# A change to a kernel

A Trainium2 kernel in raw Bass. Each change is traced through the code before it is run; then its result is given, and at the end why.

## The inputs

From the reference program:

~~~python
kernel_name = 'mk_seq_postln_d1_jaxref_r8_57fcf7'
~~~

The reference program's inputs, by name, type and shape:

~~~text
L0_attn_x: float32 [8, 1024, 128]
L0_attn_W_up: float32 [128, 512]
L0_attn_conv_w: float32 [4, 256]
L0_attn_conv_b: float32 [256]
L0_attn_Wq: float32 [64, 4, 4]
L0_attn_Wk: float32 [64, 4, 4]
L0_attn_Wv: float32 [64, 4, 4]
L0_attn_W_ig: float32 [768, 4]
L0_attn_b_ig: float32 [4]
L0_attn_W_fg: float32 [768, 4]
L0_attn_b_fg: float32 [4]
L0_attn_norm_w: float32 [256]
L0_attn_skip: float32 [256]
L0_attn_W_down: float32 [256, 128]
L0_ffn_gate_w: float32 [16, 128]
L0_ffn_ws_in: float32 [128, 128]
L0_ffn_vs_in: float32 [128, 128]
L0_ffn_ws_out: float32 [128, 128]
L0_ffn_e_win: float32 [16, 128, 64]
L0_ffn_e_vin: float32 [16, 128, 64]
L0_ffn_e_wout: float32 [16, 64, 128]
~~~

## The kernel

This version passes the check below. Parts that the changes do not touch are left out, as marked.

~~~python
from contextlib import ExitStack
import concourse.bass as bass
from concourse import mybir
F32 = mybir.dt.float32
F32R = mybir.dt.float32r
BF16 = mybir.dt.bfloat16
ALU = mybir.AluOpType
ACT = mybir.ActivationFunctionType
AX = mybir.AxisListType
P = 128
EPS_MIX = 1e-6
EPS_LN = 1e-5
NEG = -1e30
def mixer_moe_block(nc, x, W_up, conv_w, conv_b, Wq, Wk, Wv, W_ig, b_ig, W_fg, b_fg, norm_w, skip,
                    W_down, gate_w, ws_in, vs_in, ws_out, e_win, e_vin, e_wout, out):
    B, S, E = x.shape
    INNER = W_up.shape[1] // 2
# ... lines 18 to 23 left out
    NX, _, HX = e_win.shape
    NJ = NX * HX // P
    TOPK = 4
    G = 512
    NC = G // P
    HALVES = S // G
    NG = B * HALVES
    CS = S // P
    R = B * NH
    QD = Wq.shape[1]
    EARLY = B // 2
    LATE = HALVES * (B - EARLY)
    assert E == P and INNER == 2 * P and DH == 64 and NH == 4 and HX == 64 and HALVES == 2
    x_g = x.rearrange("b (f k p) e -> (b f) p k e", f=HALVES, p=P)
    out_g = out.rearrange("b (f k p) e -> (b f) p k e", f=HALVES, p=P)
# ... lines 39 to 44 stand in the diff
        def sb(name, shape, dt=F32):
            return ctx.enter_context(nc.sbuf_tensor(name, shape, dt))
        def sem(name):
            return ctx.enter_context(nc.semaphore(name))
        def sems(name, *counts):
            if not counts:
                return sem(name)
            return [sems(f"{name}_{i}", *counts[1:]) for i in range(counts[0])]
        bank = [ctx.enter_context(nc.psum_tensor(f"bank{i}", [P, 512], F32)) for i in range(8)]
        ident = sb("ident", [P, P])
        block_mask = sb("block_mask", [P, P])
        center = sb("center", [P, P])
        pair_rows = sb("pair_rows", [P, NJ, P], F32R)
# ... lines 58 to 63 left out
        gate_rows = sb("gate_rows", [NX, P])
        w_gate = sb("w_gate", [P, NX])
        w_down = sb("w_down", [P, NP, E])
        in_hi = sb("in_hi", [P, 2, NJ + 1, P], F32R)
        in_lo = sb("in_lo", [P, 2, NJ + 1, P], F32R)
        ewout = sb("ewout", [P, NJ, E])
# ... lines 70 to 97 left out
        xa = sb("xa", [P, NP, G])
        silu_z = sb("silu_z", [P, NP, G])
        xT2 = sb("xT2", [P, G])
        keyT = sb("keyT", [P, NP, G])
        vals = sb("vals", [P, NC, NH, DV])
        max_b = sb("max_b", [P, NH, G])
        D = sb("D", [P, 2, 2, 2, NP, P])
        C = sb("C", [P, 2, 2, NP, P])
        inter_w = sb("inter_w", [P, NP, G])
        keys = sb("keys", [P, 2, INNER])
        qs = sb("qs", [P, NP, G])
# ... lines 109 to 134 left out
        nrm1 = sb("nrm1", [P, NC, NH])
        nrm2 = sb("nrm2", [P, NC, NH])
        var_h = sb("var_h", [P, NC, NH])
        r_h = sb("r_h", [P, NC, NH])
        half = sb("half", [P, NC * NH])
        hn = sb("hn", [P, NC, INNER])
        mixed = sb("mixed", [P, NP, G])
        y1 = sb("y1", [P, NC, E])
        st1 = sb("st1", [P, NC, 6])
        mv1 = sb("mv1", [P, NC, 2])
        ve1 = sb("ve1", [P, NC])
        rs1 = sb("rs1", [P, NC])
# ... lines 147 to 152 stand in the diff
        w_up = sb1("w_up", [P, 2 * INNER])
        qkv_block = sb1("qkv_block", [P, 3, NP, P])
        rows = sb1("rows", [8, INNER])
        v_center = sb1("v_center", [P, NP, P])
        w_up_t = sb1("w_up_t", [P, NP, P])
        up_hi = sb1("up_hi", [P, 2 * INNER], F32R)
        up_lo = sb1("up_lo", [P, 2 * INNER], F32R)
        x_hi = sb1("x_hi", [P, HALVES, G], F32R)
        x_lo = sb1("x_lo", [P, HALVES, G], F32R)
        x_in = sb1("x_in", [P, HALVES, NC, E])
        x_t = sb1("x_t", [P, HALVES, G])
        xm = sb1("xm", [P, HALVES, NP, HALO + G])
        acc = sb1("acc", [P, HALVES, NP, G])
        xact = sb1("xact", [P, HALVES, 2 * NP, G])
        in_w = sb1("in_w", [P, 2, NJ + 1, P])
        pair_f = sb1("pair_f", [P, NJ, P])
        p1.close()
        yT = sb("yT", [P, G])
        yT_hi = sb("yT_hi", [P, G], F32R)
        yT_lo = sb("yT_lo", [P, G], F32R)
        ge = sb("ge", [P, NC, NX])
        ge1 = sb("ge1", [P, NC, NX])
        top = sb("top", [P, NC, 8])
        rest = sb("rest", [P, NC, NX + TOPK])
# ... lines 177 to 184 stand in the diff
        z2 = sb("z2", [P, NC, E])
        st2 = sb("st2", [P, NC, 6])
        mv2 = sb("mv2", [P, NC, 2])
        ve2 = sb("ve2", [P, NC])
        rs2 = sb("rs2", [P, NC])
        out_sb = sb("out_sb", [P, NC, E])
        x_loaded = sems("x_loaded", HALVES)
        xt_mm = sems("xt_mm", HALVES)
        xt_out = sems("xt_out", HALVES)
        x_lo_done = sems("x_lo_done", HALVES)
        up_mm = sems("up_mm", HALVES)
        up_out = sems("up_out", HALVES)
        halo_done = sem("halo_done")
        late_tap_done = sems("late_tap_done", HALVES)
        tap_done = sems("tap_done", HALVES)
        xact_done = sems("xact_done", HALVES)
        xact_stored = sems("xact_stored", HALVES)
        xt_stored = sems("xt_stored", HALVES)
        gate_x_mm = sems("gate_x_mm", HALVES)
        gate_mm = sems("gate_mm", HALVES)
# ... lines 205 to 223 left out
        key_mm, key_out = sems("key_mm", NP), sems("key_out", NP)
        val_mm, val_out = sems("val_mm", 2), sems("val_out", 2)
        qs_done = sem("qs_done")
        skip_done = sem("skip_done")
        score_mm, C_done = sems("score_mm", 2, 2), sems("C_done", 2, 2)
        keytok_mm, keytok_out = sems("keytok_mm", 2), sems("keytok_out", 2)
        u_mm, u_out = sems("u_mm", NC), sems("u_out", NC)
        upd_mm, kept_done, state_done = sems("upd_mm", NC), sems("kept_done", NC), sems("state_done", NC)
        sq_done, ssq_done = sem("sq_done"), sem("ssq_done")
        nrm_done = sems("nrm_done", 4)
        rh_done = sem("rh_done")
        hn_done = sem("hn_done")
        hnT_mm, mixed_done, hs_done = sems("hnT_mm", NP), sems("mixed_done", NP), sems("hs_done", NP)
        down_mm = sem("down_mm")
        y1_done, st1_done, mv1_done, ve1_done = sem("y1_done"), sem("st1_done"), sem("mv1_done"), sem("ve1_done")
        rs1_done = sem("rs1_done")
        Y_done = sem("Y_done")
        yT_mm, yT_out = sem("yT_mm"), sem("yT_out")
        yT_hi_done, yT_lo_done = sem("yT_hi_done"), sem("yT_lo_done")
        logit_mm, ge_done = sem("logit_mm"), sem("ge_done")
        route = sem("route")
        combT_mm, combT_out = sem("combT_mm"), sem("combT_out")
# ... lines 246 to 251 stand in the diff
        out_done = sem("out_done")
        def nth(g, per, i):
            return g * per + i + 1
        def alone(eng):
            eng.sem_inc(waited, 1)
        def groups(eng, mix, ffn, ready):
            for g in range(SCAN_GROUPS):
                mix(g, g - 1 if g else None, g % HALVES)
            ready()
            with eng.Fori(SCAN_GROUPS, NG - 2, HALVES) as g:
                mix(g, g - 1, 1)
                mix(g + 1, g, 0)
            mix(NG - 1, NG - 2, 1)
            ffn(NG - 1)
# ... lines 266 to 270 left out
        def taps_by(b, n):
            if isinstance(b, int) and b >= EARLY:
# ... lines 273 to 278 left out
        def prev(eng, s, g, per=1):
            if isinstance(g, int) and g == 0:
                return
            eng.wait_ge(s, g * per)
# ... lines 283 to 285 left out
        def _(sp):
# ... lines 287 to 292 left out
            load(rows[0:TAPS, :], conv_w, vec_in)
            for i, v in ((VB, conv_b), (VN, norm_w), (VS, skip), (VS + 1, skip)):
                load(rows[i:i + 1, :], v.rearrange("(a n) -> a n", a=1), vec_in)
# ... lines 296 to 302 left out
            load(b_i[:], b_ig.rearrange("(h a) -> h a", a=1).partition_broadcast(NC * B), mixer_w_in)
            load(b_f[:], b_fg.rearrange("(h a) -> h a", a=1).partition_broadcast(NC * B), mixer_w_in)
            load(w_down[:], W_down.rearrange("(s p) e -> p s e", p=P), mixer_w_in)
            assert n[0] == MIXER_DMAS, n[0]
            ffn_loads = [(ewout[:], e_wout.rearrange("(j t) h d -> (t h) j d", t=P // HX)), (wsout[:], ws_out)]
            for m, (w, w_shared) in enumerate(((e_win, ws_in), (e_vin, vs_in))):
                ffn_loads += [(in_w[:, m, 1:].rearrange("p j (t h) -> p (j t) h", h=HX), w.rearrange("e d h -> d e h")),
# ... lines 310 to 314 left out
            def phase1(b):
                first, last = isinstance(b, int) and b == 0, isinstance(b, int) and b == B - 1
                for f in range(HALVES):
                    if not last:
                        sp.wait_ge(xt_mm[f], b + 1)
                        sp.dma_start(x_in[:, f], x_g[HALVES * b + HALVES + f]).then_inc(x_loaded[f], 16)
                    if isinstance(b, int) and HALVES * b + f < FFN_DMAS:
# ... lines 322 to 349 left out
            def load_max(g):
                sp.dma_start(max_b[:], max_d[g].rearrange("h t -> (h t)").partition_broadcast(P)).then_inc(max_in, 16)
            def load_inter(g):
                for par in range(2):
                    sp.dma_start(inter_w[par * DH:(par + 1) * DH],
                                 inter_d[g].rearrange("(p two) t -> two p t", two=2)[par].partition_broadcast(DH)
                                 ).then_inc(inter_in, 16)
            def load_xa(g):
                sp.dma_start(xa[:], xact_d[g].rearrange("p (s t) -> p s t", t=G)[:, 0:NP]).then_inc(xa_in, 16)
            def load_z(g):
                sp.dma_start(silu_z[:], xact_d[g].rearrange("p (s t) -> p s t", t=G)[:, NP:]).then_inc(z_in, 16)
            def store_rows(dram, rows, s, f, part):
                by_chunk = dram.rearrange("(b f) h (k t) -> f k b h t", f=HALVES, k=NC)
                n = R // 2
                for k in range(NC):
                    r = k * R + part * n
                    sp.dma_start(by_chunk[f, k, batches(part)], rows[r:r + n, f]).then_inc(s, 16)
# ... lines 367 to 371 left out
            def load_decay(part):
                sp.wait_ge(decay_stored, 16 * (part + 1))
                c = slice(part * EARLY * CS, (part + 1) * EARLY * CS)
                for par in range(2):
                    for p in range(NP):
                        sp.dma_start(decay[par * DH:(par + 1) * DH, p, c],
                                     decay_d[2 * p + par, batches(part)].rearrange("b c -> (b c)").partition_broadcast(DH)
# ... lines 379 to 404 left out
            def mix(g, f, part):
                first = isinstance(g, int) and g == 0
                if isinstance(g, int) and g == 1:
# ... lines 408 to 410 left out
                sp.wait_ge(arg_sub, nth(g, 4, 3))
                if not (isinstance(g, int) and g == NG - 1):
                    load_max(g + 1)
                    if first:
                        late(3)
                    sp.wait_ge(val_mm[1], g + 1)
                    sp.dma_start(xT2[:], xt_d[g + 1]).then_inc(xT_in, 16)
                    sp.wait_ge(qs_done, g + 1)
                    load_inter(g + 1)
                    if first:
                        late(4)
                    elif isinstance(g, int) and g == 2:
                        store_decay(1)
                        store_maxima(1, 0)
                        store_maxima(1, 1)
                        load_decay(1)
# ... lines 427 to 432 stand in the diff
                    for p in range(NP):
                        sp.wait_ge(hs_done[p], g + 1)
# ... lines 435 to 440 stand in the diff
                    sp.wait_ge(y1_done, g + 1)
# ... lines 442 to 454 stand in the diff
            pool.memset(ident[:], 0.0).then_inc(pool_const, 1)
            pool.memset(block_mask[:], 1.0).then_inc(pool_const, 1)
            pool.memset(center[:], -1.0 / DH).then_inc(pool_const, 1)
            pool.memset(pair_f[:], 0.0).then_inc(pool_const, 1)
            pool.memset(xm[:, 0, :, 0:HALO], 0.0).then_inc(pool_const, 1)
            pool.memset(g_pad[:], 0.0).then_inc(pool_const, 1)
            pool.wait_ge(pool_const, 6)
            pool.affine_select(out=ident[:], in_=ident[:], compare_op=ALU.not_equal, fill=1.0, base=0,
                               pattern=[[-1, P]], channel_multiplier=1).then_inc(pool_const, 1)
            bm = block_mask[:].rearrange("p (b d) -> p b d", d=QD)
            pool.affine_select(out=bm, in_=bm, compare_op=ALU.is_ge, fill=0.0, base=0,
                               pattern=[[-QD, P // QD], [0, QD]], channel_multiplier=1).then_inc(pool_const, 1)
# ... lines 467 to 473 left out
            pool.tensor_tensor(center[:], center[:], ident[:], ALU.add).then_inc(pool_const, 1)
# ... lines 475 to 477 left out
            for m in range(3):
                for s in range(NP):
                    i = pool.tensor_tensor(qkv_block[:, m, s].rearrange("p (b d) -> p b d", d=QD), mask,
                                           qkv_small[:, m, s].unsqueeze(1).to_broadcast([P, P // QD, QD]), ALU.mult)
            i.then_inc(blocks_made, 1)
            halves = pair_f[:].rearrange("r j (t m) -> r j t m", t=P // HX)
            for part in range(2):
                pool.affine_select(out=halves, in_=halves, compare_op=ALU.not_equal, fill=1.0, base=-NX * part,
                                   pattern=[[-2, NJ], [-1, 2], [0, HX]], channel_multiplier=1).then_inc(pool_const, 1)
# ... lines 487 to 491 left out
            for m in range(2):
                pool.wait_ge(in_split, 1 + m)
                pool.tensor_tensor(in_lo[:, m], in_w[:, m], in_hi[:, m].bitcast(F32), ALU.subtract).then_inc(in_split, 1)
            pool.memset(vals[:, :, :, DH:DV], 1.0).then_inc(phase2_const, 1)
            masked = pool.to_reg(NEG)
            def args(g, kp):
# ... lines 498 to 500 left out
                for par in range(2):
                    prev(pool, C_done[kp][par], g)
                    pool.tensor_tensor(
                        D[:, kp, par],
                        a_g.rearrange("p k (s two) -> p two k s", two=2)[:, par, 2 * kp:2 * kp + 2]
                        .unsqueeze(3).to_broadcast([P, 2, NP, P]),
                        max_b[:].rearrange("p (s two) (k t) -> p two k s t", two=2, k=NC)[:, par, 2 * kp:2 * kp + 2],
                        ALU.subtract).then_inc(arg_sub, 1)
                for par in range(2):
                    pool.wait_ge(arg_sub, nth(g, 4, 2 * kp + par))
                    alone(pool)
# ... lines 512 to 516 left out
            def weigh_queries(g):
                pool.wait_ge(xa_in, 16 * (g + 1))
                pool.wait_ge(inter_in, 32 * (g + 1))
                prev(pool, u_mm[NC - 1], g)
                pool.tensor_tensor(qs[:], xa[:], inter_w[:], ALU.mult).then_inc(qs_done, 1)
            def mix(g, f, part):
                dec = decay[:].rearrange("p s (g k) -> p g k s", k=NC)[:, bass.ds(g, 1)].rearrange("p g k s -> p (g k) s")
                for k in range(NC):
                    if k:
                        pool.wait_ge(state_done[k - 1], g + 1)
                    else:
                        prev(pool, state_done[NC - 1], g)
                    if (part, k) in ((0, 0), (1, NC - 1)):
                        pool.sem_inc(kept_done[k], 1)
                    else:
                        pool.tensor_tensor(kept[:], state[:], dec[:, k, :].unsqueeze(2).to_broadcast([P, NP, 2 * DV]),
                                           ALU.mult).then_inc(kept_done[k], 1)
                    if k == 0:
                        prev(pool, down_mm, g)
                        alone(pool)
                    if k < NP:
                        pool.tensor_scalar(mixed[:, k], xa[:, k], vecs[:, k, VS:VS + 1], None, ALU.mult
                                           ).then_inc(skip_done, 1)
                    if k in (2, 3) and not (isinstance(g, int) and g == NG - 1):
                        args(g + 1, k - 2)
                for kp in range(2):
                    c = slice(2 * kp, 2 * kp + 2)
                    pool.wait_ge(nrm_done[3], nth(g, 2, kp))
                    pool.tensor_tensor(r_h[:, c].rearrange("p k h -> p (k h)"), var_h[:, c].rearrange("p k h -> p (k h)"),
                                       half[:, 0:2 * NH], ALU.pow).then_inc(rh_done, 1)
                    pool.wait_ge(rh_done, nth(g, 2, kp))
                    pool.tensor_tensor(hn[:, c].rearrange("p k (h d) -> p (k h) d", d=DH),
                                       u_sb[:, c].rearrange("p k h d -> p (k h) d")[:, :, 0:DH],
                                       r_h[:, c].rearrange("p k h -> p (k h)").unsqueeze(2).to_broadcast([P, 2 * NH, DH]),
                                       ALU.mult).then_inc(hn_done, 1)
                if not (isinstance(g, int) and g == NG - 1):
# ... lines 553 to 555 left out
                if f is not None:
# ... lines 557 to 565 left out
            pool.memset(gext[:, :, NX:NX + TOPK], -1.0).then_inc(phase2_const, 1)
            pool.memset(half[:], -0.5).then_inc(phase2_const, 1)
            pool.memset(combT[:].bitcast(F32), 0.0).then_inc(phase2_const, 1)
            pool.wait_ge(decay_in, 16 * 2 * NP)
            pool.wait_ge(phase2_const, 5)
            def ready():
                pool.wait_ge(back_out, 2 * BACK)
                pool.wait_ge(decay_in, 16 * 4 * NP)
            groups(pool, mix, ffn, ready)
        @block.scalar
        def _(act):
            def copy(dst, src):
                return act.activation(dst, src, ACT.Copy)
            def phase1_xact(b, f):
                if not (isinstance(b, int) and b == 0):
# ... lines 581 to 586 left out
            def phase1_xt(b, f, n=0):
                act.wait_ge(xt_mm[f], b + 1)
                if not (isinstance(b, int) and b == 0):
# ... lines 590 to 592 left out
                copy(x_hi[:, f], bank[n][:])
                copy(x_t[:, f], bank[n][:]).then_inc(xt_out[f], 1)
            def phase1(b):
                first = isinstance(b, int) and b == 0
                for f in range(HALVES):
# ... lines 598 to 601 left out
                    for p in range(NP):
                        act.wait_ge(up_mm[f], b * 2 * NP + p + 1)
                        copy(xm[:, f, p, HALO:], bank[1 + p][:]).then_inc(up_out[f], 1)
# ... lines 605 to 618 left out
                    if f == 0:
                        act.wait_ge(up_out[0], b * 2 * NP + NP)
                        copy(xm[:, 1, :, 0:HALO], xm[:, 0, :, G:G + HALO]).then_inc(halo_done, 1)
# ... lines 622 to 626 left out
            def fold_parts():
                act.wait_ge(fold1_mm, 1)
                act.activation(w_key[:].rearrange("p s d -> p (s d)"), bank[5][:, 0:INNER], ACT.Copy, scale=DH ** -0.5)
                copy(v_center[:].rearrange("p s d -> p (s d)"), bank[5][:, INNER:])
                copy(w_up_t[:].rearrange("p s d -> p (s d)"), bank[6][:, 0:INNER])
                n8, small = 2 * NH * NP, bank[6][:, INNER:]
                copy(g_pad[:, 0:NP, :, R - NH:R], small[:, 0:n8].rearrange("p (s t h) -> p s t h", s=NP, t=2))
                copy(g_v[:].rearrange("p s d -> p (s d)"), small[:, n8:2 * n8])
                copy(w_gate[:], small[:, 2 * n8:2 * n8 + NX]).then_inc(fold1_out, 1)
            def fold_products():
                act.wait_ge(fold2_mm, 1)
                copy(w_val[:], bank[7][:, 0:INNER])
                copy(g_pad[:, NP, :, R - NH:R],
                     bank[7][:, INNER:INNER + 2 * NH].rearrange("p (t h) -> p t h", t=2)).then_inc(weights_ready, 1)
            def mix_front(g):
                for p in range(NP):
                    act.wait_ge(key_mm[p], g + 1)
                    prev(act, keytok_mm[1], g)
                    copy(keyT[:, p], bank[1 + p][:]).then_inc(key_out[p], 1)
                act.wait_ge(val_mm[0], g + 1)
                copy(vals[:, 0:2, :, 0:DH].rearrange("p k h d -> p (k h) d"),
                     bank[3][:].rearrange("p (q d) -> p q d", d=DH)).then_inc(val_out[0], 1)
            def decays(g):
                for q in range(4):
                    act.wait_ge(arg_masked, nth(g, 4, q))
# ... lines 652 to 680 left out
            def mix(g, f, part):
                first, second = (isinstance(g, int) and g == i for i in range(2))
                if isinstance(f, int) and f == 0:
# ... lines 684 to 686 left out
                if f is not None:
                    ffn_head(f)
                for j in range(NJ + 1):
                    if f is not None:
# ... lines 691 to 693 left out
                    if j in U_SLOT:
# ... lines 695 to 698 left out
                        if k == 0:
                            prev(act, hn_done, g, 2)
                        copy(u_sb[:, k].rearrange("p h d -> p (h d)"), bank[3][:, 0:NH * DV]).then_inc(u_out[k], 1)
                        if k % 2:
                            c = slice(k - 1, k + 1)
                            act.wait_ge(u_out[k], g + 1)
                            if k == 1:
                                prev(act, ssq_done, g, 2)
                            else:
                                act.wait_ge(ssq_done, nth(g, 2, 0))
# ... lines 709 to 711 left out
                last = isinstance(g, int) and g == NG - 1
# ... lines 713 to 716 left out
                if not last:
                    decays(g + 1)
                if not last:
                    mix_front(g + 1)
            def ffn_head(f):
                act.wait_ge(yT_mm, f + 1)
                prev2(act, z2_done, f)
                copy(yT[:], bank[7][:]).then_inc(yT_out, 1)
                copy(yT_hi[:], bank[7][:]).then_inc(yT_hi_done, 1)
                if isinstance(f, int) and f == 0:
                    scan_logs(1)
                act.wait_ge(logit_mm, f + 1)
                act.activation(ge[:].rearrange("p k e -> p (k e)"), bank[6][:, 0:NC * NX], ACT.Exp,
                               scale=-1.0).then_inc(ge_done, 1)
# ... lines 731 to 738 stand in the diff
                act.activation(s_in[:, j % 2], bank[4][:], ACT.Silu).then_inc(silu_done, 1)
            def ffn(f):
                ffn_head(f)
                for j in range(NJ + 1):
                    ffn_slot(f, j)
            def late_xm(h):
                b, f = late_half(h)
                act.wait_ge(tap_done[f], taps_by(b, 0))
                for p in range(NP):
                    act.wait_ge(up_mm[f], b * 2 * NP + p + 1)
                    copy(xm[:, f, p, HALO:], bank[LATE_UP[p]][:]).then_inc(up_out[f], 1)
# ... lines 750 to 752 left out
                for p in range(NP):
                    act.wait_ge(up_out[f], b * 2 * NP + p + 1)
                    act.activation(acc[:, f, p], xm[:, f, p, 0:G], ACT.Identity, bias=vecs[:, p, VB:VB + 1],
# ... lines 756 to 758 left out
            def late_xact(h):
                b, f = late_half(h)
                phase1_xact(*late_half(h - 1))
                if f == 0 and h < LATE:
                    act.wait_ge(up_out[0], b * 2 * NP + NP)
                    copy(xm[:, 1, :, 0:HALO], xm[:, 0, :, G:G + HALO]).then_inc(halo_done, 1)
# ... lines 765 to 782 left out
            def scan_ends(s):
                act.wait_ge(ends_mm, s + 1)
                copy(end_rows[:].rearrange("r k t f -> r (k t f)"), ends_bank(s)[0:R, 0:NC * 2 * HALVES]).then_inc(act_scan, 1)
# ... lines 786 to 816 left out
            for h in (2, 3):
                copy(max_b[:, h], bank[(1, 2, 3, 0)[h]][:]).then_inc(max_in, 4)
# ... lines 819 to 821 left out
            copy(inter_w[:, 0], bank[3][:]).then_inc(inter_in, 16)
# ... lines 823 to 827 left out
            groups(act, mix, ffn, lambda: None)
        @block.vector
        def _(dve):
# ... lines 831 to 833 left out
            dve.tensor_tensor(up_lo[:], w_up[:], up_hi[:].bitcast(F32), ALU.subtract).then_inc(up_split, 1)
# ... lines 835 to 837 left out
            def x_low(b, f):
                dve.wait_ge(xt_out[f], b + 1)
                dve.tensor_tensor(x_lo[:, f], x_t[:, f], x_hi[:, f].bitcast(F32), ALU.subtract
                                  ).then_inc(x_lo_done[f], 1)
            def tap(b, f, t):
                for p in range(NP):
                    a, src = acc[:, f, p], xm[:, f, p, t:t + G]
                    if t == 0:
# ... lines 846 to 848 left out
                        if not (isinstance(b, int) and b == 0):
                            dve.wait_ge(xact_done[f], b)
                        i = dve.tensor_scalar(a, src, vecs[:, p, 0:1], vecs[:, p, VB:VB + 1], ALU.mult, ALU.add)
                    else:
                        if t == 1 and isinstance(b, int) and b >= EARLY:
# ... lines 854 to 856 left out
                        i = dve.scalar_tensor_tensor(a, src, vecs[:, p, t:t + 1], a, ALU.mult, ALU.add)
# ... lines 858 to 868 left out
            def late(n):
                for _ in range(n):
                    h, step = divmod(late_done[0], TAPS)
# ... lines 872 to 891 left out
            def scan_chunks(s):
# ... lines 893 to 895 left out
                for f in range(HALVES):
                    i = dve.tensor_tensor_scan(lfc[:, f], min_f[:, f], log_f[:, f], 0.0, ALU.add, ALU.subtract)
                i.then_inc(dve_scan, 1)
                dve.wait_ge(dve_scan, d + 3)
                dve.tensor_tensor(flat_rows(rows_a), flat_rows(pre_i), flat_rows(lfc), ALU.subtract).then_inc(dve_scan, 1)
# ... lines 901 to 907 left out
            def scan_carry(s):
# ... lines 909 to 923 left out
                dve.tensor_tensor(rows_decay[:], carry_rows[:, 0:CS], end_max[:], ALU.subtract).then_inc(dve_scan, 1)
            def scan_maxima(s):
# ... lines 926 to 936 left out
                dve.tensor_scalar(neg_end[:], last_max, -1.0, None, ALU.mult).then_inc(dve_scan, 1)
                dve.tensor_tensor(flat_rows(rows_floor), flat_rows(lfc), flat_rows(run_max), ALU.add).then_inc(dve_scan, 1)
            def back(s, n):
                dve.wait_ge(back_mm, 2 * BACK if s else n + 1)
                d = (a_tok, w_tok, floor_tok)[n][:].rearrange("p b f k h -> p f k b h")
                rows = back_bank(s, n)[:, 0:CS * R].rearrange("p (f k b h) -> p f k b h", f=HALVES, k=NC, b=B)
                for f in range(HALVES):
                    if n == 2:
                        j = dve.tensor_scalar(d[:, f, :, batches(s)], rows[:, f, :, batches(s)], EPS_MIX, None, ALU.add)
                    else:
                        j = dve.tensor_copy(d[:, f, :, batches(s)], rows[:, f, :, batches(s)])
# ... lines 948 to 972 left out
            def weigh_scores(g, kp):
                for par in range(2):
                    dve.wait_ge(D_done, nth(g, 4, 2 * kp + par))
# ... lines 976 to 978 left out
                    dve.tensor_tensor(C[:, par].rearrange("p k s t -> p (k s t)"), bank[1 + par][:],
                                      D[:, kp, par].rearrange("p k s t -> p (k s t)"), ALU.mult
                                      ).then_inc(C_done[kp][par], 1)
            def weigh_keys(g, kp, part):
                dve.wait_ge(keytok_mm[kp], g + 1)
                n = 1 if kp and part else 2
                dve.tensor_tensor(keys[:, 0:n].rearrange("p k (h d) -> p (k h) d", d=DH),
                                  bank[0][:, 0:n * INNER].rearrange("p (q d) -> p q d", d=DH),
                                  of_group(w_tok, g)[:, 2 * kp:2 * kp + n, :].rearrange("p k h -> p (k h)")
                                  .unsqueeze(2).to_broadcast([P, n * NH, DH]), ALU.mult).then_inc(keytok_out[kp], 1)
# ... lines 989 to 1004 left out
            def head_scale(g, kp):
                c, now = slice(2 * kp, 2 * kp + 2), nth(g, 2, kp)
                dve.wait_ge(u_out[2 * kp + 1], g + 1)
                total = u_sb[:, c, :, DH]
                dve.scalar_tensor_tensor(nrm[:, c], total, -1.0, total, ALU.mult, ALU.max).then_inc(nrm_done[0], 1)
# ... lines 1010 to 1013 left out
                dve.scalar_tensor_tensor(nrm2[:, c], nrm1[:, c], EPS_MIX, nrm1[:, c], ALU.mult, ALU.mult
# ... lines 1015 to 1020 left out
                dve.scalar_tensor_tensor(var_h[:, c], ssq[:, c], 1.0 / DH, nrm2[:, c], ALU.mult, ALU.add
                                         ).then_inc(nrm_done[3], 1)
            def gate_heads(g):
                dve.wait_ge(skip_done, nth(g, NP, NP - 1))
                dve.wait_ge(z_in, 16 * (g + 1))
                for p in range(NP):
                    dve.wait_ge(hnT_mm[p], g + 1)
                    dve.scalar_tensor_tensor(mixed[:, p], bank[1 + p][:], vecs[:, p, VN:VN + 1], mixed[:, p],
                                             ALU.mult, ALU.add).then_inc(mixed_done[p], 1)
                for p in range(NP):
                    dve.wait_ge(mixed_done[p], g + 1)
                    dve.tensor_tensor(mixed[:, p], mixed[:, p], silu_z[:, p], ALU.mult
                                      ).then_inc(hs_done[p], 1)
            flat = lambda t: t[:].rearrange("p k e -> p (k e)")
            def statistics(g, src, st, mv, ve, st_s, mv_s, ve_s):
# ... lines 1036 to 1039 left out
                alone(dve)
# ... lines 1041 to 1045 left out
            def normalise(dst, src, mv, rs, s):
                for k in range(NC):
                    i = dve.tensor_scalar(dst[:, k], src[:, k], mv[:, k, 0:1], rs[:, k:k + 1], ALU.subtract, ALU.mult)
# ... lines 1049 to 1071 left out
            def mix(g, f, part):
                first = isinstance(g, int) and g == 0
# ... lines 1074 to 1076 left out
                if f is not None:
                    routing(f, 0)
                for j in range(NJ + 2):
                    if f is not None:
                        ffn_slot(f, j)
                    if isinstance(g, int):
                        scan_steps(g, j)
                    for what, arg in DVE_SLOT.get(j, ()):
                        if first:
                            late(LATE_STEPS.get((what, arg), 0))
                        if what == "route":
                            if f is not None:
                                routing(f, arg)
                        else:
                            {"C": weigh_scores, "K": lambda g, kp: weigh_keys(g, kp, part),
                             "S": lambda g, k: update_state(g, k, part), "R": head_scale}[what](g, arg) \
                                if arg is not None else gate_heads(g)
                if first:
                    late(6)
                mixer_out(g)
                if first:
                    assert late_done[0] == LATE * TAPS, late_done[0]
                    scan_gates(1)
                if f is not None:
                    ffn_sum(f)
                mixer_norm(g)
                if not (isinstance(g, int) and g == NG - 1):
                    mix_front(g + 1)
                yT_low(g)
                if f is not None:
                    ffn_norm(f)
# ... lines 1108 to 1113 stand in the diff
                if part == 0:
                    dve.wait_ge(ge_done, f + 1)
                    dve.tensor_scalar(ge1[:], ge[:], 1.0, None, ALU.add).then_inc(route, 1)
                    after(1)
                    dve.reciprocal(gext[:, :, 0:NX], ge1[:]).then_inc(route, 1)
                elif part == 1:
                    after(2)
                    alone(dve)
                    for k in range(NC):
                        i = dve.max(top[:, k], gext[:, k])
                    i.then_inc(route, 1)
                    after(3)
                    dve.memset(top[:, :, TOPK:8], -1.0).then_inc(route, 1)
                    after(4)
                    alone(dve)
                    for k in range(NC):
                        i = dve.match_replace(rest[:, k], top[:, k], gext[:, k], 0.0)
                    i.then_inc(route, 1)
                elif part == 2:
                    after(5)
                    dve.tensor_tensor(chosen[:], gext[:, :, 0:NX], rest[:, :, 0:NX], ALU.subtract).then_inc(route, 1)
                    after(6)
                    dve.tensor_reduce(csum[:], chosen[:], AX.X, ALU.add).then_inc(route, 1)
# ... lines 1137 to 1149 stand in the diff
                    dve.wait_ge(silu_done, nth(f, NJ + 1, j))
                    dve.wait_ge(vin_mm, nth(f, NJ + 1, j))
                    if j >= 3:
                        dve.wait_ge(h2_done, nth(f, NJ, j - 3))
                    dst = h2 if j == 0 else h1
# ... lines 1155 to 1162 stand in the diff
                dve.wait_ge(z2_done, f + 2)
                statistics(f, z2, st2, mv2, ve2, st2_done, mv2_done, ve2_done)
            def ffn_norm(f):
                dve.wait_ge(rs2_done, f + 1)
                prev(dve, out_stored, f, 16)
                normalise(out_sb, z2, mv2, rs2, out_done)
            def ffn(f):
                routing(f, 0)
                for j in range(NJ + 2):
                    ffn_slot(f, j)
                    if j == 0:
                        routing(f, 1)
# ... lines 1175 to 1181 left out
            groups(dve, mix, ffn, lambda: None)
        @block.tensor
        def _(pe):
            pe.wait_ge(pool_const, IDENT)
            def fold_parts():
# ... lines 1187 to 1189 left out
                for s in range(NP):
# ... lines 1191 to 1194 left out
                    pe.transpose(bank[6][:, c], w_up[:, c], ident[:])
# ... lines 1196 to 1199 left out
                pe.transpose(small[:, 2 * n8:2 * n8 + NX], gate_rows[:], ident[0:NX, 0:NX]).then_inc(fold1_mm, 1)
# ... lines 1201 to 1224 left out
            def phase1_xt(b, f, n=0):
# ... lines 1226 to 1228 left out
                elif not (isinstance(b, int) and b == 0):
                    pe.wait_ge(xt_out[1], b)
                for k in range(NC):
                    i = pe.transpose(bank[n][:, k * P:(k + 1) * P], x_in[:, f, k], ident[:])
                i.then_inc(xt_mm[f], 1)
            def phase1_up(b, f, q):
                if f:
                    pe.wait_ge(up_out[0], b * 2 * NP + q + 1)
                elif not (isinstance(b, int) and b == 0):
# ... lines 1238 to 1301 left out
            for s in range(NP):
                i = pe.transpose(bank[7][:, s * 8:(s + 1) * 8], rows[:, s * P:(s + 1) * P], ident[0:8, 0:8])
# ... lines 1304 to 1317 left out
            def mix_keys(g):
                pe.wait_ge(xa_in, 16 * (g + 1))
                for p in range(NP):
                    prev(pe, mixed_done[p], g)
                    pe.matmul(bank[1 + p][:], w_key[:, p], xa[:, p], start=True, stop=True).then_inc(key_mm[p], 1)
            def mix_values(g):
                pe.wait_ge(xT_in, 16 * (g + 1))
                prev(pe, y1_done, g)
                prev(pe, state_done[NC - 1], g)
# ... lines 1327 to 1348 left out
            def key_tokens(g, kp, part):
                pe.wait_ge(state_done[1] if kp else val_out[1], g + 1)
                for k in range(1 if kp and part else 2):
                    for p in range(NP):
                        i = pe.transpose(bank[0][:, k * INNER + p * P:k * INNER + (p + 1) * P],
                                         keyT[:, p, (2 * kp + k) * P:(2 * kp + k + 1) * P], ident[:])
                i.then_inc(keytok_mm[kp], 1)
            def chunk(g, k, part):
                kp, kk = k // 2, k % 2
                pe.wait_ge(u_out[k - 1] if k else val_out[0], g + 1)
                if k == 0:
                    if isinstance(g, int) and g == 0:
# ... lines 1361 to 1363 left out
                    prev(pe, state_done[NC - 1], g)
# ... lines 1365 to 1386 left out
            def head_transposes(g):
                pe.wait_ge(hn_done, nth(g, 2, 1))
                if isinstance(g, int) and g == 2:
                    pe.wait_ge(back_out, 2 * BACK)
                for p in range(NP):
                    pe.wait_ge(C_done[1][p], g + 1)
                    for k in range(NC):
                        i = pe.transpose(bank[1 + p][:, k * P:(k + 1) * P], hn[:, k, p * P:(p + 1) * P], ident[:])
# ... lines 1395 to 1406 left out
            def ffn_head(f):
                pe.wait_ge(Y_done, f + 1)
                prev2(pe, z2_done, f)
                for k in range(NC):
                    i = pe.transpose(bank[7][:, k * P:(k + 1) * P], Y[:, k], ident[:])
                i.then_inc(yT_mm, 1)
            def ffn_logits(f):
                pe.wait_ge(yT_out, f + 1)
                for k in range(NC):
                    i = pe.matmul(bank[6][:, k * NX:(k + 1) * NX], yT[:, k * P:(k + 1) * P], w_gate[:], start=True, stop=True)
                i.then_inc(logit_mm, 1)
            def ffn_in(f, j):
                for m, (done, free) in enumerate(((hin_mm, silu_done), (vin_mm, h1_done))):
                    if j:
                        pe.wait_ge(free, nth(f, NJ + 1, j - 1))
                    elif m == 0:
                        pe.wait_ge(yT_hi_done, f + 1)
                    o = bank[4 + m][:]
                    pe.matmul(o, in_hi[:, m, j], yT_hi[:], start=True, stop=False)
                    pe.matmul(o, in_lo[:, m, j], yT_hi[:], start=False, stop=False)
                    if j == 0 and m == 0:
                        pe.wait_ge(yT_lo_done, f + 1)
                    pe.matmul(o, in_hi[:, m, j], yT_lo[:], start=False, stop=True).then_inc(done, 1)
            def combine_transposes(f):
# ... lines 1431 to 1437 stand in the diff
                    pe.wait_ge(h2_done, nth(f, NJ, j - 2))
                else:
                    pe.wait_ge(combT_out, f + 1)
                pe.matmul(bank[6][:], pair_rows[:, j - 1], combT[:], start=True, stop=True).then_inc(bc_mm, 1)
            def ffn_out(f, j):
                if j:
                    pe.wait_ge(h2_done, nth(f, NJ, j - 1))
                else:
                    pe.wait_ge(h1_done, nth(f, NJ + 1, 0))
                w = ewout[:, j - 1] if j else wsout[:]
                for k in range(NC):
                    i = pe.matmul(bank[7][:, k * P:(k + 1) * P], h2[:, j % 2, k * P:(k + 1) * P], w,
                                  start=(j == k == 0), stop=(j == NJ), skip_group_check=True)
                if j == NJ:
                    i.then_inc(o_mm, 1)
            def ffn_slot(f, j):
                if j == 2:
# ... lines 1455 to 1461 stand in the diff
            def late_steps(what, arg):
                if (what, arg) == ("C", 0):
                    late_first(4)
                elif (what, arg) == ("K", 1):
                    late_gates(4)
                    late_second(4)
                elif (what, arg) == ("C", 2):
                    late_first(5)
                    late_gates(5)
                elif (what, arg) == ("C", 3):
                    late_second(5)
                    late_first(6)
# ... lines 1474 to 1483 left out
            def mix(g, f, part):
                first = isinstance(g, int) and g == 0
                if f is not None:
# ... lines 1487 to 1493 left out
                if f is not None:
                    ffn_logits(f)
                for j in range(NJ + 3):
                    if isinstance(g, int):
                        scan_steps(g, j)
                    if f is not None:
                        ffn_slot(f, j)
                    for what, arg in PE_SLOT.get(j, ()):
                        {"S": scores, "K": lambda g, kp: key_tokens(g, kp, part),
                         "C": lambda g, k: chunk(g, k, part), "D": down}[what](g, arg) \
                            if arg is not None else head_transposes(g)
                        if first:
                            late_steps(what, arg)
                if not (isinstance(g, int) and g == NG - 1):
                    mix_front(g + 1)
            def stay_warm(f, n):
                pe.wait_ge(silu_done, (f + 1) * (NJ + 1))
                for i in range(n):
                    pe.matmul(bank[4][:], in_hi[:, 0, 0], yT_hi[:], start=True, stop=True)
            def ffn(f):
# ... lines 1514 to 1516 left out
                for j in range(NJ + 3):
                    ffn_slot(f, j)
            def back(s, n):
                pe.wait_ge(act_scan, s * ACT_SCAN + SCAN_INTER + 1 + n) if n else pe.wait_ge(dve_scan, s * DVE_SCAN + 6)
                for f in range(HALVES):
                    i = pe.transpose(back_bank(s, n)[:, f * P:(f + 1) * P], (rows_a, rows_w, rows_floor)[n][:, f], ident[:])
                i.then_inc(back_mm, 1)
            def scan_ends(s):
                pe.wait_ge(dve_scan, s * DVE_SCAN + 6)
                for k in range(NC):
                    i = pe.matmul(ends_bank(s)[0:R, k * 2 * HALVES:(k + 1) * 2 * HALVES], ident[:, k * R:(k + 1) * R],
                                  ends[:].rearrange("p t f -> p (t f)"), start=(k == 0), stop=True, skip_group_check=True)
                i.then_inc(ends_mm, 1)
            def scan_carry(s):
# ... lines 1531 to 1533 left out
                for k in range(NC):
                    i = pe.matmul(ends_bank(s)[k * R:(k + 1) * R, NC * 2 * HALVES:NC * 2 * HALVES + HALVES],
                                  ident[0:R, 0:R], carried[:, k], start=True, stop=True, skip_group_check=True)
# ... lines 1537 to 1557 left out
            for h in range(NH):
                if h == NH - 1:
                    pe.wait_ge(back_out, 1)
                for k in range(NC):
                    i = pe.matmul(bank[(1, 2, 3, 0)[h]][:, k * P:(k + 1) * P],
                                  ident[:, k * R + h:k * R + h + 1].to_broadcast([P, P]), run_max[:, 0],
# ... lines 1564 to 1570 left out
            for p in range(NP):
                for k in range(NC):
                    for par in range(2):
                        r = k * R + 2 * p + par
                        i = pe.matmul(bank[(3, 0)[p]][par * DH:(par + 1) * DH, k * P:(k + 1) * P],
                                      ident[:, r:r + 1].to_broadcast([P, DH]), rows_inter[:, 0],
# ... lines 1577 to 1587 left out
            groups(pe, mix, ffn, lambda: None)
PE_SLOT = {0: (("C", 0),), 1: (("C", 1), ("S", 1), ("K", 1)), 2: (("C", 2),), 3: (("C", 3),),
           6: (("H", None),), 8: (("D", 0),), 9: (("D", 1),)}
DVE_SLOT = {0: (("route", 1), ("S", 0), ("route", 2)), 1: (("S", 1), ("route", 3), ("C", 1), ("K", 1)), 2: (("S", 2), ("R", 0)),
            3: (("S", 3),), 4: (("R", 1),), 6: (("H", None),)}
U_SLOT = {0: 0, 1: 1, 2: 2, 3: 3}
IDENT = 7
CONSTS = 12
LATE_UP = (4, 6)
LATE_STEPS = {("S", 0): 2, ("S", 1): 2, ("C", 1): 1, ("K", 1): 1, ("S", 2): 1, ("S", 3): 3, ("H", None): 4}
SCAN_GROUPS = 3
SCAN_CHUNKS_SLOT, SCAN_ENDS_SLOT, SCAN_CARRY_SLOT, SCAN_MAX_SLOT, SCAN_BACK_SLOT = 3, 5, 6, 7, 5
SCAN_DECAY = 10
SCAN_MAX = 12
DVE_SCAN = 14
SCAN_DECAY_EXP = 5
SCAN_INTER = 7
# ... lines 1605 to 1610 stand in the diff
        'L0_attn_W_down', 'L0_ffn_gate_w', 'L0_ffn_ws_in', 'L0_ffn_vs_in', 'L0_ffn_ws_out', 'L0_ffn_e_win',
        'L0_ffn_e_vin', 'L0_ffn_e_wout']
_OUTS = [((8, 1024, 128), 'float32')]
def kernel(**inputs):
    import numpy as _np
    import concourse.bacc as _bacc
    from concourse import mybir as _mybir
    from concourse.bass_utils import run_bass_kernel_spmd as _run
    nc = _bacc.Bacc("TRN2", target_bir_lowering=False, num_devices=1)
    arrays, args = {}, []
    for name in _INS:
        a = _np.ascontiguousarray(inputs[name])
        arrays[f"in_{name}_dram"] = a
        args.append(nc.dram_tensor(f"in_{name}_dram", a.shape, _mybir.dt.from_np(a.dtype), kind="ExternalInput").ap())
    for i, (shape, dtype) in enumerate(_OUTS):
        dt = _mybir.dt.from_np(_np.dtype(dtype))
        args.append(nc.dram_tensor(f"out_{i}_dram", shape, dt, kind="ExternalOutput").ap())
# ... lines 1628 to 1630 left out
~~~

## The check

Each version is built for the chip and then run in the instruction-level simulator with its race detector on. The run must end, and the outputs must be finite and agree with the reference within bounds. A version can fail by a data race, a semaphore race, a deadlock, NaN or inf, wrong values, a read of memory that it has not written, or a refusal by the build. The simulator fills memory that was never written with NaN and refuses most reads of bytes that still belong to an earlier tile. The race detector takes semaphore waits and drains, with what follows from them, as order. Queue order serves between TensorE's matmuls and transposes, except in the row-tile case below; on another engine it does not order a compute instruction's write after an earlier compute instruction's read, whatever the distance. It also counts as data races, when nothing orders them, two engines on one PSUM bank and 32-partition quadrant, reads included; two matmuls from different row tiles of one tiling mode into one bank and quadrant; and two Pool instructions in which different Q7 cores both read or both write the same 16 partitions, the cores being counted from each operand's start partition. A wait on an engine's compute instruction covers its earlier compute instructions. Most reads of SBUF or PSUM bytes last written under another tensor's name are refused, padding included.

## Change 1, to the kernel above

~~~diff
--- before.py
+++ after.py
@@ -39,6 +39,7 @@
     xact_d = nc.dram_tensor("xact_scratch", [NG, P, 2 * NP * G], F32).ap()
     xt_d = nc.dram_tensor("xt_scratch", [NG, P, G], F32).ap()
     max_d = nc.dram_tensor("max_scratch", [NG, NH, G], F32).ap()
+    weight_d = nc.dram_tensor("weight_scratch", [NG, NX - NX_MM, G], F32).ap()
     inter_d = nc.dram_tensor("inter_scratch", [NG, NH, G], F32).ap()
     decay_d = nc.dram_tensor("decay_scratch", [NH, B, CS], F32).ap()
     with ExitStack() as ctx:
@@ -147,6 +148,7 @@
         Y = sb("Y", [P, NC, E])
         gext = sb("gext", [P, NC, NX + TOPK])
         combT = sb("combT", [P, G], F32R)
+        full_rows = sb("full_rows", [3 * NX, G])
         p1 = ExitStack()
         def sb1(name, shape, dt=F32):
             return p1.enter_context(nc.sbuf_tensor(name, shape, dt))
@@ -177,8 +179,8 @@
         chosen = sb("chosen", [P, NC, NX])
         csum = sb("csum", [P, NC])
         crec = sb("crec", [P, NC])
-        comb = sb("comb", [P, NC, NX])
-        comb2 = sb("comb2", [P, NC, 2 * NX], F32R)
+        comb3 = sb("comb3", [P, NC, 3 * NX])
+        row_b = sb("row_b", [P, 2, (NX - NX_MM) // 4, G])
         s_in = sb("s_in", [P, 2, G])
         h1 = sb("h1", [P, 2, G])
         h2 = sb("h2", [P, 2, G])
@@ -246,6 +248,7 @@
         hin_mm, vin_mm = sem("hin_mm"), sem("vin_mm")
         silu_done, h1_done = sem("silu_done"), sem("h1_done")
         bc_mm, h2_done = sem("bc_mm"), sem("h2_done")
+        weight_stored, row_in = sem("weight_stored"), sems("row_in", 2)
         o_mm = sem("o_mm")
         z2_done, st2_done, mv2_done, ve2_done = sem("z2_done"), sem("st2_done"), sem("mv2_done"), sem("ve2_done")
         rs2_done = sem("rs2_done")
@@ -427,6 +430,8 @@
                     sp.wait_ge(skip_done, nth(g, NP, NP - 1))
                     sp.wait_ge(score_mm[1][1], g + 1)
                     load_xa(g + 1)
+                    if f is not None:
+                        weight_rows(f)
                     if first:
                         late(5)
                         late(6)
@@ -435,6 +440,8 @@
                     load_z(g + 1)
                     if first:
                         late(7)
+                if isinstance(g, int) and g == NG - 1:
+                    weight_rows(f)
                 if f is not None:
                     store(f)
                 if not (isinstance(g, int) and g == NG - 1):
@@ -442,13 +449,25 @@
                     sp.dma_start(x_res[:], x_g[g + 1]).then_inc(x_res_in, 16)
                 if first:
                     late_xact(LATE)
+            def weight_rows(f):
+                sp.wait_ge(combT_out, f + 1)
+                sp.dma_start(weight_d[f], full_rows[2 * NX + NX_MM:]).then_inc(weight_stored, 16)
+                sp.wait_ge(weight_stored, 16 * (f + 1))
+                prev(sp, h2_done, f, NJ)
+                for i in range(2):
+                    for t in range(2):
+                        rows = weight_d[f].rearrange("(i n t) x -> i t n x", i=2, t=2)[i, t]
+                        sp.dma_start(row_b[t * HX:(t + 1) * HX, i], rows.partition_broadcast(HX)).then_inc(row_in[i], 16)
+            def last(f):
+                weight_rows(f)
+                store(f)
             def store(f):
                 sp.wait_ge(out_done, f + 1)
                 sp.dma_start(out_g[f], out_sb[:]).then_inc(out_stored, 16)
             def ready():
                 sp.wait_ge(max_stored, 32 * HALVES * NC)
                 sp.wait_ge(rows_stored, 32 * HALVES * NC)
-            groups(sp, mix, store, ready)
+            groups(sp, mix, last, ready)
             sp.wait_ge(out_stored, 16 * NG)
         @block.gpsimd
         def _(pool):
@@ -731,8 +750,10 @@
             def ffn_slot(f, j):
                 if j == 2:
                     act.wait_ge(combT_mm, f + 1)
-                    prev(act, bc_mm, f, NJ)
-                    copy(combT[0:2 * NX], bank[6][0:2 * NX, :]).then_inc(combT_out, 1)
+                    prev(act, bc_mm, f, NJ_MM)
+                    prev(act, weight_stored, f, 16)
+                    copy(combT[0:2 * NX], bank[6][0:2 * NX, :])
+                    copy(full_rows[2 * NX:], bank[6][2 * NX:3 * NX, :]).then_inc(combT_out, 1)
                 act.wait_ge(hin_mm, nth(f, NJ + 1, j))
                 if j >= 2:
                     act.wait_ge(h1_done, nth(f, NJ + 1, j - 2))
@@ -1108,6 +1129,7 @@
             def yT_low(f):
                 dve.wait_ge(yT_hi_done, f + 1)
                 dve.tensor_tensor(yT_lo[:], bank[7][:], yT_hi[:].bitcast(F32), ALU.subtract).then_inc(yT_lo_done, 1)
+            comb, comb2 = comb3[:, :, 2 * NX:], comb3[:, :, 0:2 * NX].bitcast(F32R)
             def routing(f, part):
                 def after(n):
                     dve.wait_ge(route, f * ROUTE + n)
@@ -1137,13 +1159,13 @@
                     after(7)
                     dve.reciprocal(crec[:], csum[:]).then_inc(route, 1)
                     after(8)
-                    dve.tensor_tensor(comb[:], chosen[:], crec[:].unsqueeze(2).to_broadcast([P, NC, NX]), ALU.mult
+                    dve.tensor_tensor(comb, chosen[:], crec[:].unsqueeze(2).to_broadcast([P, NC, NX]), ALU.mult
                                       ).then_inc(route, 1)
                 else:
                     after(9)
-                    dve.tensor_copy(comb2[:, :, 0:NX], comb[:]).then_inc(route, 1)
+                    dve.tensor_copy(comb2[:, :, 0:NX], comb).then_inc(route, 1)
                     after(10)
-                    dve.tensor_tensor(comb2[:, :, NX:], comb[:], comb2[:, :, 0:NX].bitcast(F32), ALU.subtract
+                    dve.tensor_tensor(comb2[:, :, NX:], comb, comb2[:, :, 0:NX].bitcast(F32), ALU.subtract
                                       ).then_inc(route, 1)
             def ffn_slot(f, j):
                 if j <= NJ:
@@ -1155,8 +1177,14 @@
                     dve.tensor_tensor(dst[:, j % 2], s_in[:, j % 2], bank[5][:], ALU.mult).then_inc(h1_done, 1)
                 if j >= 2:
                     dve.wait_ge(h1_done, nth(f, NJ + 1, j - 1))
-                    dve.wait_ge(bc_mm, nth(f, NJ, j - 2))
-                    dve.tensor_tensor(h2[:, (j - 1) % 2], h1[:, (j - 1) % 2], bank[6][:], ALU.mult).then_inc(h2_done, 1)
+                    if j - 1 <= NJ_MM:
+                        dve.wait_ge(bc_mm, nth(f, NJ_MM, j - 2))
+                        row = bank[6][:]
+                    else:
+                        i, n = divmod(j - 2 - NJ_MM, 2)
+                        dve.wait_ge(row_in[i], 32 * (f + 1))
+                        row = row_b[:, i, n]
+                    dve.tensor_tensor(h2[:, (j - 1) % 2], h1[:, (j - 1) % 2], row, ALU.mult).then_inc(h2_done, 1)
             def ffn_sum(f):
                 dve.wait_ge(o_mm, f + 1)
                 dve.tensor_tensor(flat(z2), bank[7][:], flat(Y), ALU.add).then_inc(z2_done, 1)
@@ -1431,7 +1459,7 @@
                 pe.wait_ge(route, (f + 1) * ROUTE)
                 pe.wait_ge(ge_done, f + 1)
                 for k in range(NC):
-                    i = pe.transpose(bank[6][0:2 * NX, k * P:(k + 1) * P], comb2[:, k].bitcast(F32), ident[:])
+                    i = pe.transpose(bank[6][0:3 * NX, k * P:(k + 1) * P], comb3[:, k], ident[:])
                 i.then_inc(combT_mm, 1)
             def combine_rows(f, j):
                 if j > 1:
@@ -1455,7 +1483,7 @@
                     combine_transposes(f)
                 if j <= NJ:
                     ffn_in(f, j)
-                if 2 <= j <= NJ + 1:
+                if 2 <= j <= NJ_MM + 1:
                     combine_rows(f, j - 1)
                 if j >= 2:
                     ffn_out(f, j - 2)
@@ -1605,6 +1633,8 @@
 ACT_SCAN = 10
 BACK = 3
 ROUTE = 11
+NJ_MM = 4
+NX_MM = 8
 WARM = 20
 _INS = ['L0_attn_x', 'L0_attn_W_up', 'L0_attn_conv_w', 'L0_attn_conv_b', 'L0_attn_Wq', 'L0_attn_Wk', 'L0_attn_Wv',
         'L0_attn_W_ig', 'L0_attn_b_ig', 'L0_attn_W_fg', 'L0_attn_b_fg', 'L0_attn_norm_w', 'L0_attn_skip',
~~~

### Trace

1. Hunks in order.
 - weight_d: new DRAM scratch [NG, NX-NX_MM, G].
 - full_rows: [3*NX, G], allocated before the p1 buffers.
 - comb and comb2 merge into comb3 [P, NC, 3*NX]; row_b [P, 2, (NX-NX_MM)//4, G] is new, in space after p1.close().
 - Semaphores weight_stored and row_in[0..1].
 - SP: weight_rows(f) after load_xa, once in mix NG-1, and in last(f).
 - ACT slot 2: bc_mm count becomes NJ_MM, a wait on weight_stored, a second copy into full_rows.
 - DVE routing: comb and comb2 are views.
 - DVE ffn_slot: bank 6 for chunks 1..NJ_MM, row_b afterwards.
 - PE: transposes of 3*NX columns; combine_rows only for slots 2..NJ_MM+1.
 - Constants NJ_MM = 4, NX_MM = 8.

2. Sizes. The line giving NX is left out. A start at 2*NX = 32 and row_b holding chunks 5..8 fit NX = 16, NJ = 8, which also fits PE_SLOT reaching slot 9. Then full_rows is [48, 512], 2048 bytes; row_b is 2*2*512*4 = 8192 bytes. comb3 takes 4*48*4 = 768 bytes, equal to the old 256 + 512. The SBUF total cannot be formed from the printed lines.

3. Are the operands legal? The transpose takes comb3[:, k], [128, 48] F32, to bank[6][0:48, 128 columns], inside one bank. ACT copies bank[6][32:48] to full_rows[32:48]; both start at partition 32. comb2 is still written through an F32R view, and the transposes read F32. All 48 columns are written by routing parts 2 and 3 before `pe.wait_ge(route, (f + 1) * ROUTE)`. This closes.

4. Is comb now overwritten while PE reads it? The write for f+1 is routing part 2 in slot 0. DVE waited in f for `bc_mm` nth(f, 4, 3), and those matmuls follow the transposes on PE. That wait closes it.

5. Does the right expert reach the right row? SP stores full_rows[40:48], experts 8..15. The rearrangement "(i n t)" gives expert 8+4i+2n+t on partitions 64t..64t+63. DVE slot 6: divmod(0, 2) = (0, 0), experts 8 and 9, chunk 5. Slot 7: (0, 1), 10 and 11. Slot 8: (1, 0), 12 and 13. Slot 9: (1, 1), 14 and 15. Shapes are [64, 2, 512] on both sides, and row_b is written completely. Values agree.

6. Semaphore counts. bc_mm rises 4 per f; DVE asks for 4f+1..4f+4 in slots 2..5, ACT asks 4f. weight_stored rises 16 per f; SP asks 16(f+1), ACT asks 16f before refilling full_rows. row_in[i] gets two DMAs of 16, and DVE asks the full 32(f+1). The next f's DMAs wait `prev(sp, h2_done, f, NJ)`, which follows all DVE reads of row_b for f-1. The DRAM read follows the full weight_stored count, as the Trainium skill requires in its DMA page for a read of what an earlier DMA wrote. No semaphore race here.

7. Can SP be late forever? In mix g it needs arg_sub, val_mm[1], qs_done, skip_done and score_mm[1][1] for g, all produced by slot 1 or earlier, then combT_out from slot 2. DVE needs row_in only in slot 6. In g = 2, store_decay(1), store_maxima(1, ...) and load_decay(1) come first; their waits are partly left out. head_transposes(2) in slot 6 waits `back_out, 2 * BACK`, so back runs by slot 5 and the maxima of slot 7 belong to an earlier mix. No cycle shows. The last mix calls weight_rows(NG-2) and last(NG-1) covers the final one: 16 calls.

8. Does row_b overlay live phase-1 bytes? Its first DMA follows combT_out = 1, hence ACT, PE and DVE work of mix 1 up to there. The special waits of mix 1 are left out, so nothing is claimed about phase-1 stores still in flight.

9. Removed waits: for chunks 5..8, DVE no longer waits on bc_mm. What else did that wait give? It ordered the write of h2[:, (j-1) % 2] after PE's read of the chunk previously in that half. PE slot j issues `ffn_in(f, j)`, then combine_rows(f, j-1), then `ffn_out(f, j - 2)`. DVE slot j writes chunk j-1 over chunk j-3, which ffn_out(f, j-3) reads in PE slot j-1. The old bc_mm of PE slot j came after it.

10. Slot 6: DVE writes h2[:, 1], over chunk 3, read by ffn_out(3) in PE slot 5. DVE has waited `vin_mm` nth(f, 9, 6), from ffn_in in PE slot 6, later than that read. Slot 7 closes by vin_mm for 7. Slot 8 writes h2[:, 1] over chunk 5, read in PE slot 7, and closes by vin_mm for 8.

11. Slot 9 = NJ+1: `if j <= NJ:` is false, so vin_mm and silu_done are not waited on. What remains is h1_done nth(f, 9, 8), DVE's own, and row_in[1] >= 32(f+1), already met in slot 8. The write is h2[:, 8 % 2] = h2[:, 0]. Its previous content is chunk 6, read by ffn_out(f, 6), whose matmuls use `h2[:, j % 2, ...]` in PE slot 8, after ffn_in(f, 8). The newest PE event DVE holds is vin_mm for 8, signalled before those four matmuls.

12. Could another wait stand between? DVE_SLOT has no entry for 8 or 9; in the Fori mixes scan_steps is not called. ACT's silu(8) follows only hin_mm, also before ffn_out(6). SP's row_in increments follow combT_out and earlier h2_done counts, far before. PE's wait on h2_done for chunk 6 orders the read after chunk 6's write, not before chunk 8's. So the read of h2[:, 0] by PE and the write by DVE are unordered, in every f, with f = 0 in mix 1 first.

13. PE bank 6 in the remaining slots: DVE's last read there is slot 5, and logits for f+1 follow ffn_out waits on all h2_done. That is ordered.

14. Weighing: values, counts and slots agree, and no cycle appears. The lost bc_mm wait in DVE slot 9 leaves a write-after-read pair on h2 with no path between PE and DVE, and that holds on every schedule because no semaphore connects them. The forecast is that the race detector reports a data race on h2, half 0, between ffn_out(f, 6) and the last h2 product.

Verdict before the run: it fails with a data race (chance of passing: 6 in 100).

### Result

The version failed with a data race.

~~~text
RaceCondition: Single-core race (core 0)
WRITE(h2) without proper synchronization with prior op READ(h2) which is PE instruction #950, but this WRITE is only synchronized with PE instructions through #949.
Prior Instruction I-4828 :  PE Matmult wait:S[h2_done]>=6 out=[dt.float32@bank7_set:[[512, 128], [1, 128]]] in=[dt.float32@ewout_set+640:[[1024, 128], [1, 128]], dt.float32@h2_set:[[1024, 128], [1, 128]]] start_tensor_calc=False stop_tensor_calc=False tile_size=(128, 128) tile_position=(0, 0) 
Current Instruction I-2431 : DVE TensorTensor wait:S[row_in_1]>=32 out=[dt.float32@h2_set:[[1024, 128], [1, 512]]] in=[dt.float32@h1_set:[[1024, 128], [1, 512]], dt.float32@row_b_set+1536:[[2048, 128], [1, 512]]] op=AluOpType.mult  update:S[h2_done]++1
~~~

## Trying a fix

Step 11 found this fault. I-2431, waiting on row_in_1 >= 32, is the chunk 8 product; PE #950, I-4828 (h2_done >= 6, ewout +640), is the first matmul of ffn_out(0, 6). Synchronization through #949 falls one short. A count raised by ffn_out(f, 6)'s last matmul must gate slot NJ + 1.

~~~diff
--- before.py
+++ after.py
@@ -249,4 +249,5 @@
         silu_done, h1_done = sem("silu_done"), sem("h1_done")
         bc_mm, h2_done = sem("bc_mm"), sem("h2_done")
+        h2_read = sem("h2_read")
         weight_stored, row_in = sem("weight_stored"), sems("row_in", 2)
         o_mm = sem("o_mm")
@@ -1184,4 +1185,6 @@
                         i, n = divmod(j - 2 - NJ_MM, 2)
                         dve.wait_ge(row_in[i], 32 * (f + 1))
+                        if j == NJ + 1:
+                            dve.wait_ge(h2_read, f + 1)
                         row = row_b[:, i, n]
                     dve.tensor_tensor(h2[:, (j - 1) % 2], h1[:, (j - 1) % 2], row, ALU.mult).then_inc(h2_done, 1)
@@ -1479,4 +1482,6 @@
                 if j == NJ:
                     i.then_inc(o_mm, 1)
+                elif j == NJ - 2:
+                    i.then_inc(h2_read, 1)
             def ffn_slot(f, j):
                 if j == 2:
~~~

h2_read rises once per f, after all four reads of chunk 6, and DVE waits f + 1 before chunk 8's write. PE needs only chunk 6 from DVE slot 7, so no cycle arises; the next increment follows later h2_done waits, hence this wait. Slots 6 to 8 remain covered by vin_mm. One more semaphore and the unprinted phase-1 overlay under row_b are the remaining risks, both moderate to small. Chance of passing: 87 in 100.

The patched version passed the check.

The pass bears out the cure: `h2_read` adds the one missing order, keeps the change whole and gives up only the unsafe overlap; it was not run on a chip. "PE needs only chunk 6 from DVE slot 7" is false: `ffn_in(f, 8)` also waits `pe.wait_ge(free, nth(f, NJ + 1, j - 1))`, `h1_done` from slot 7. "Must gate" is too strong: a later PE count, from `ffn_out(f, 7)`, would also order the write.

## Why change 1 failed

A write that reuses a double-buffered half which another engine read last needs a wait on a count raised after that read; the check takes waits and drains as order. The passing kernel had one: `bc_mm` nth(f, NJ, 7), raised by `combine_rows(f, 8)` behind `ffn_out(f, 6)` on PE. The Trainium skill's architecture page calls unsynchronised concurrent access a real hazard, so a chip is exposed too; whether its timing would corrupt the sums was not run.

The trace in hindsight. The forecast was right. Steps 9 to 11 decided it.

Step 12 is false in "ACT's silu(8) follows only hin_mm": at j = 8 ACT also waits on `h1_done` nth(f, NJ + 1, 6). That is a DVE count and orders no later PE read, so the conclusion stands. Step 12 also excused `scan_steps` only for the Fori mixes, yet claimed "every f"; its body is left out and it is called in mix 1. The message settles f = 0.

Step 2 is false in "The line giving NX is left out": `NX, _, HX = e_win.shape` is printed; the sizes it inferred stand. Steps 7 and 8 rested on left-out lines. The patched version's pass settles both doubts for the simulator, since the slots and `row_b` are unchanged.

To carry over. When a change drops a semaphore wait, as here where a matmul result is replaced by data from another source, list what that wait also ordered, such as the reuse of double-buffered halves, and test the first and last slots separately, where other waits of the loop body can fall away.
